# A change to a kernel

A Trainium2 kernel in raw Bass. Each change is traced through the code before it is run; then its result is given, and at the end why.

## The inputs

From the reference program:

~~~python
kernel_name = 'mk_conv_seq_d1_conv_nhwc128_r4_9134ee'
~~~

The reference program's inputs, by name, type and shape:

~~~text
x: float32 [8, 16, 128, 32]
L0_conv_g1: float32 [32]
L0_conv_b1: float32 [32]
L0_conv_qkv_w: float32 [32, 96]
L0_conv_qkv_b: float32 [96]
L0_conv_rpb: float32 [441, 4]
L0_conv_proj_w: float32 [32, 32]
L0_conv_proj_b: float32 [32]
L0_conv_g2: float32 [32]
L0_conv_b2: float32 [32]
L0_conv_fc1_w: float32 [32, 128]
L0_conv_fc1_b: float32 [128]
L0_conv_fc2_w: float32 [128, 32]
L0_conv_fc2_b: float32 [32]
~~~

## The kernel

This version passes the check below. Parts that the changes do not touch are left out, as marked.

~~~python
from contextlib import ExitStack
import concourse.bass as bass
from concourse import mybir
B, H, W, C = 8, 16, 128, 32
HEADS, HD = 4, 8
WH, WW, SHIFT = 4, 32, 2
TOK = WH * WW
GW = W // WW
NG = H // WH
WPI = GW * NG
F = 4 * C
IMG = WPI * C
SCALE = HD ** -0.5
EPS = 1e-5
SLOT_PARTS = ((0, 0, 0, 1, 2, 1), (2, 1, 0, 0, 0, 1))
HIGH, MID, LOW = 0, 1, 2
AUX = 6
NBUF = 3
ROW = GW * 2 * NG * TOK
PAIRS = B * WPI // 2
PPI = WPI // 2
GROUPS = PAIRS // 2
OCTETS = PAIRS // 4
LEAD = 4
AV_LAG = 2
NPROB = 4
_WIDTHS = dict(g1=1, b1=1, qkb=2, qks=1, colscale=128, wqk=256, ident=128,
# ... lines 28 to 32 left out
NPCOL = _at
PSPLIT = PCOL["g2"][0]
def swin_kernel(nc, x, params, rel_i_in, rel_j_in, aux_in, scratch, out):
    fp32, bf16 = mybir.dt.float32, mybir.dt.bfloat16
    ALU, ACT, AX = mybir.AluOpType, mybir.ActivationFunctionType, mybir.AxisListType
    with ExitStack() as ctx:
        def sb(name, shape, dt=fp32):
            return ctx.enter_context(nc.sbuf_tensor(name, shape, dt))
        def sem(name):
            return ctx.enter_context(nc.semaphore(name))
        def two(name):
            return [sem(name + "0"), sem(name + "1")]
        X = sb("X", [128, B * IMG])
        par = sb("par", [128, NPCOL])
        def P(name):
            lo, hi = PCOL[name]
            return par[:, lo:hi]
# ... lines 50 to 72 left out
        xc = sb("xc", [128, 2, IMG])
        sq = sb("sq", [128, 2, IMG])
        yn = sb("yn", [128, 2, IMG])
        yT = sb("yT", [128, 2, 512])
        yT2 = sb("yT2", [128, B, 512])
# ... lines 78 to 83 left out
        rec = sb("rec", [128, 32])
        onorm = sb("onorm", [128, 256])
        onT = sb("onT", [128, 256])
        mT2 = sb("mT2", [128, 512])
        res = sb("res", [128, 2, IMG])
        hT = [t[:, 2, :].bitcast(fp32) for t in (q_rows, k_rows)]
        def psum(name, cols):
            return ctx.enter_context(nc.psum_tensor(name, [128, cols], fp32))
        ps1, ps2, pq = psum("ps1", 1024), psum("ps2", 1024), psum("pq", 1024)
        pav, pch = psum("pav", 512), psum("pch", 512)
        Q0, Q1 = pq[:, 0:512], pq[:, 512:1024]
        FC1 = (ps1, pq, ps2)
        d_x = [sem(f"d_x{b}") for b in range(B)]
        d_par, d_reli, d_relj = two("d_par"), sem("d_reli"), sem("d_relj")
        d_aux = [sem(f"d_aux{i}") for i in range(NBUF)]
        d_scr = [sem("d_scr_hi"), sem("d_scr_mid"), sem("d_scr_lo")]
        d_first = two("d_first")
        d_qk = [sem(f"d_qk{i}") for i in range(NBUF)]
        d_m = two("d_m")
        d_out = two("d_out")
        zero_q, zero_k, va_ready, half_ready = sem("zero_q"), sem("zero_k"), sem("va_ready"), sem("half_ready")
        w_ready, b_ps, b_ready, pb_ps, pb_ready = (sem("w_ready"), sem("b_ps"), sem("b_ready"), sem("pb_ps"),
                                                   sem("pb_ready"))
        ident_ready, reli_ready = sem("ident_ready"), sem("reli_ready")
        relj_hi, relj_rest, relj_mid, relj_ready = sem("relj_hi"), sem("relj_rest"), sem("relj_mid"), sem("relj_ready")
        sum_done, mean_done, xc_done, sq_done = two("sum_done"), two("mean_done"), two("xc_done"), two("sq_done")
        vsum_done, var_done, rstd_done, yn_done = two("vsum_done"), two("var_done"), two("rstd_done"), two("yn_done")
        yTp_done = two("yTp_done")
        yT_done, yT2_done, xpb_done = sem("yT_done"), sem("yT2_done"), sem("xpb_done")
# ... lines 113 to 116 left out
        s2_done, exp_done, av_done = sem("s2_done"), sem("exp_done"), sem("av_done")
# ... lines 118 to 120 left out
        fc1_done, gelu_done, fc2_done = sem("fc1_done"), sem("gelu_done"), sem("fc2_done")
        mT2_done, mlp_done, res_done = sem("mT2_done"), sem("mlp_done"), sem("res_done")
        block = ctx.enter_context(nc.Block())
        def after(eng, s, count):
            if count > 0:
                eng.wait_ge(s, count)
        def first_norm(n):
            return (1, 0) if n == 1 else (0, max(n - 1, 0))
        def second_norm(m):
            return 1, m + 1
        def img(b):
            return X[:, b * IMG:(b + 1) * IMG]
        def per_window(t):
            return t.rearrange("p (n c) -> p n c", c=C)
        def gather_first(eng, part, qk, half):
            eng.wait_ge(d_scr[part], 16)
            eng.wait_ge((zero_q, zero_k)[qk], 1)
            for s in range(6):
                if SLOT_PARTS[qk][s] == part:
                    dst = (q_rows, k_rows)[qk][s:128:8, 0, :].rearrange("p (a n) -> p a n", a=GW)
                    src = scratch[0, part, qk].rearrange("a e n -> e a n")
                    eng.dma_start(dst[:, 2 * half:2 * half + 2], src[:, 2 * half:2 * half + 2]) \
                        .then_inc(d_first[half], 16)
        def window_rows(P_, hh, wi):
            at = ((P_ % PPI // 2 * 2 + hh) * NG + 2 * (P_ % 2) + wi) * TOK
            return slice(at, at + TOK)
        def gathered(n):
            return 16 * (13 * (n // NBUF) + (12 if n % NBUF else 0))
        FIRST = -LEAD
        @block.sync
        def _(sp):
# ... lines 152 to 155 left out
            def aux_rows(i):
                sp.wait_ge(zero_q, i + 1)
                sp.dma_start(q_rows[AUX:128:8, i, :].bitcast(fp32), aux_in[0]).then_inc(d_aux[i], 16)
                sp.wait_ge(zero_k, i + 1)
                sp.dma_start(k_rows[AUX:128:8, i, :].bitcast(fp32), aux_in[1]).then_inc(d_aux[i], 16)
# ... lines 161 to 166 left out
            def scatter(n, part):
                if n > 2:
                    sp.wait_ge(d_qk[(n - 2) % NBUF], gathered(n - 2))
                if n == 2:
                    for half in range(2):
                        sp.wait_ge(d_first[half], 192)
                sp.wait_ge((hi_done, mid_done, lo_done)[part], 2 * n + 2)
                sp.dma_start(scratch[n % 2, part].rearrange("a b e n -> (a b e) n"),
                             parts[:, n % 2, part, :, :].rearrange("p a n -> p (a n)")).then_inc(d_scr[part], 16)
            def gather(n, part, qk):
                sp.wait_ge(d_scr[part], 16 * (n + 1))
                if n >= NBUF:
                    sp.wait_ge(s2_done, PPI * (n - NBUF + 1))
                else:
                    sp.wait_ge((zero_q, zero_k)[qk], n + 1)
                for s in range(6):
                    if SLOT_PARTS[qk][s] == part:
                        dst = (q_rows, k_rows)[qk][s:128:8, n % NBUF, :].rearrange("p (a n) -> p a n", a=GW)
                        src = scratch[n % 2, part, qk].rearrange("a e n -> e a n")
                        sp.dma_start(dst, src).then_inc(d_qk[n % NBUF], 16)
            def clear_max(n):
                sp.wait_ge(s2_done, PPI * (n - NBUF + 1))
                dst = q_rows[AUX:128:32, n % NBUF, :].bitcast(fp32)
                sp.dma_start(dst, aux_in[0, 0:1, :].to_broadcast([4, ROW // 2])).then_inc(d_qk[n % NBUF], 16)
            def send_max(k):
                b, wx = k // GW, k % GW
                for at, t, done in ((AUX, m_hi, mhi_done), (AUX + 32, m_mid, mmid_done)):
                    sp.wait_ge(done, k + 1)
                    sp.dma_start(q_rows[at:128:64, b % NBUF, wx * 1024:(wx + 1) * 1024],
                                 t[:, k % 2, :]).then_inc(d_m[k % 2], 16)
# ... lines 197 to 203 left out
            for p in range(FIRST, PAIRS):
# ... lines 205 to 213 left out
                if s == 1 and b + 4 < B:
                    sp.dma_start(img(b + 4), x[:, (b + 4) * IMG:(b + 5) * IMG]).then_inc(d_x[b + 4], 16)
                if n < B:
                    if s == 3 and n >= NBUF:
                        clear_max(n)
                    if s == 4:
                        scatter(n, HIGH)
                    if s == 5:
                        scatter(n, MID)
                        gather(n, HIGH, 0)
                    if s == 6:
                        scatter(n, LOW)
                        gather(n, HIGH, 1)
                    if s == 7:
                        gather(n, MID, 0)
                        gather(n, MID, 1)
            for m in range(B):
                sp.wait_ge(res_done, m + 1)
                sp.dma_start(out[:, m * IMG:(m + 1) * IMG], res[:, m % 2, :]).then_inc(d_out[m % 2], 16)
            for i in range(2):
                sp.wait_ge(d_out[i], 16 * (B // 2))
        @block.gpsimd
        def _(pool):
            pool.memset(q_rows[:, 0, :].bitcast(fp32), 0.0).then_inc(zero_q, 1)
            pool.memset(neghalf[:], -0.5).then_inc(half_ready, 1)
            pool.memset(va[:], 0.0).then_inc(va_ready, 1)
            pool.wait_ge(va_ready, 1)
            pool.memset(va[:, :, 16:].rearrange("p a (n c) -> p a n c", c=32)[:, :, :, HD:HD + 1],
                        1.0).then_inc(va_ready, 1)
            pool.wait_ge(half_ready, 1)
            def center(t, n):
                i, seq = t
                pool.wait_ge(mean_done[i], seq + 1)
                after(pool, yn_done[i], seq)
                pool.tensor_tensor(per_window(xc[:, i, :]), per_window(img(n)),
                                   mean[:, i, :].unsqueeze(2).to_broadcast([128, WPI, C]),
                                   ALU.subtract).then_inc(xc_done[i], 1)
            def power(t):
                i, seq = t
                pool.wait_ge(var_done[i], seq + 1)
                after(pool, yn_done[i], seq)
                pool.tensor_tensor(rstd[:, i, :], var[:, i, :], neghalf[:], ALU.pow).then_inc(rstd_done[i], 1)
            def scale(t):
                i, seq = t
                pool.wait_ge(rstd_done[i], seq + 1)
                pool.wait_ge(xc_done[i], seq + 1)
                after(pool, yTp_done[i], seq)
                pool.tensor_tensor(per_window(yn[:, i, :]), per_window(xc[:, i, :]),
                                   rstd[:, i, :].unsqueeze(2).to_broadcast([128, WPI, C]),
                                   ALU.mult).then_inc(yn_done[i], 1)
            def low_part(n, hh):
                pool.wait_ge(mid_done, 2 * n + hh + 1)
                after(pool, d_scr[LOW], 16 * (n - 1))
                pool.tensor_tensor(parts[:, n % 2, LOW, hh, :], rest[:, hh, :], parts[:, n % 2, MID, hh, :],
                                   ALU.subtract).then_inc(lo_done, 1)
            def add_proj_bias(b):
                pool.wait_ge(pb_ready, 1)
                pool.wait_ge(xc_done[first_norm(b)[0]], first_norm(b)[1] + 1)
                pool.tensor_tensor(per_window(img(b)), per_window(img(b)),
                                   pb[:].unsqueeze(1).to_broadcast([128, WPI, C]), ALU.add).then_inc(xpb_done, 1)
            power(first_norm(0))
            power(first_norm(1))
            for n in range(2):
                for hh in range(2):
                    low_part(n, hh)
            pool.memset(q_rows[:, 1, :].bitcast(fp32), 0.0).then_inc(zero_q, 1)
            center(first_norm(2), 2)
            power(first_norm(2))
            scale(first_norm(2))
            pool.memset(q_rows[:, 2, :].bitcast(fp32), 0.0).then_inc(zero_q, 1)
            for p in range(0, PAIRS + 1):
                b, s = p // PPI, p % PPI
                n = b + 2
                if s == 0 and 0 <= b - 2 < B:
                    scale(second_norm(b - 2))
                if s == 2 and b < B:
                    add_proj_bias(b)
                if s == 2 and b + 3 < B:
                    center(first_norm(b + 3), b + 3)
                if s == 2 and n < B:
                    low_part(n, 0)
                if s == 4 and b + 3 < B:
                    power(first_norm(b + 3))
                if s == 5 and n < B:
                    low_part(n, 1)
                if s == 5 and 0 <= b - 1 < B:
                    center(second_norm(b - 1), b - 1)
                if s == 6 and b + 3 < B:
                    scale(first_norm(b + 3))
                if s == 7 and 0 <= b - 1 < B:
                    power(second_norm(b - 1))
            i, seq = second_norm(B - 1)
            pool.wait_ge(xc_done[i], seq + 1)
            pool.wait_ge(vsum_done[i], seq)
            pool.tensor_tensor(sq[:, i, :], xc[:, i, :], xc[:, i, :], ALU.mult).then_inc(sq_done[i], 1)
            power(second_norm(B - 1))
            scale(second_norm(B - 1))
        @block.vector
        def _(dve):
            dve.memset(k_rows[:, 0, :].bitcast(fp32), 0.0).then_inc(zero_k, 1)
            def means(t, n):
                i, seq = t
                after(dve, xc_done[i], seq)
                dve.tensor_reduce(ssum[:, i, :], per_window(img(n)), AX.X, ALU.add).then_inc(sum_done[i], 1)
                dve.wait_ge(sum_done[i], seq + 1)
                dve.tensor_scalar(mean[:, i, :], ssum[:, i, :], 1.0 / C, None, ALU.mult).then_inc(mean_done[i], 1)
            def variances(t):
                i, seq = t
                dve.wait_ge(sq_done[i], seq + 1)
                after(dve, rstd_done[i], seq)
                dve.tensor_reduce(vsum[:, i, :], per_window(sq[:, i, :]), AX.X, ALU.add).then_inc(vsum_done[i], 1)
                dve.wait_ge(vsum_done[i], seq + 1)
                dve.tensor_scalar(var[:, i, :], vsum[:, i, :], 1.0 / C, EPS, ALU.mult, ALU.add).then_inc(var_done[i], 1)
            def center(t, n):
                i, seq = t
                dve.wait_ge(mean_done[i], seq + 1)
                after(dve, yn_done[i], seq)
                dve.tensor_tensor(per_window(xc[:, i, :]), per_window(img(n)),
                                  mean[:, i, :].unsqueeze(2).to_broadcast([128, WPI, C]),
                                  ALU.subtract).then_inc(xc_done[i], 1)
            def scale(t):
                i, seq = t
                dve.wait_ge(rstd_done[i], seq + 1)
                dve.tensor_tensor(per_window(yn[:, i, :]), per_window(xc[:, i, :]),
                                  rstd[:, i, :].unsqueeze(2).to_broadcast([128, WPI, C]),
                                  ALU.mult).then_inc(yn_done[i], 1)
            def remainder(n, hh, src):
                after(dve, lo_done, 2 * (n - 1) + hh + 1)
                dve.wait_ge(hi_done, 2 * n + hh + 1)
                dve.scalar_tensor_tensor(rest[:, hh, :], src, qk_bias[:, hh:hh + 1], parts[:, n % 2, HIGH, hh, :],
                                         ALU.add, ALU.subtract).then_inc(rest_done, 1)
            def row_max(j):
                k = j // 2
                if j % 2 == 0:
                    after(dve, mT_done, k - 1)
                dve.wait_ge(s1_done, j + 1)
                dst = negm[:, k % 2].rearrange("p (a g) -> p a g", g=NG)[:, :, 2 * (j % 2):2 * (j % 2) + 2]
                dve.tensor_reduce(dst, ps1[:].rearrange("p (a u n) -> p a u n", u=2, n=TOK), AX.X, ALU.max,
                                  negate=True).then_inc(max_done, 1)
            def middle_max(k):
                dve.wait_ge(mhi_done, k + 1)
                after(dve, d_m[k % 2], 32 * (k // 2))
                dve.tensor_tensor(m_mid[:, k % 2, :], Q1[0:16, 0:TOK], m_hi[:, k % 2, :],
                                  ALU.subtract).then_inc(mmid_done, 1)
            def normalize(q):
                dve.wait_ge(otok_done, q + 1)
                o = pch[:].rearrange("p (n c) -> p n c", c=16)
                after(dve, on_done, q)
                dve.reciprocal(rec[:].unsqueeze(2), o[:, :, HD:HD + 1]).then_inc(rec_done, 1)
                dve.wait_ge(rec_done, q + 1)
                dve.tensor_tensor(onorm[:].rearrange("p (n d) -> p n d", d=HD), o[:, :, 0:HD],
                                  rec[:].unsqueeze(2).to_broadcast([128, 32, HD]), ALU.mult).then_inc(on_done, 1)
            def add_attention(q):
                dve.wait_ge(proj_done, q + 1)
                dve.wait_ge(xpb_done, q // 2 + 1)
                xs = img(q // 2).rearrange("p (g t c) -> p t g c", g=NG, t=GW)[:, 2 * (q % 2):2 * (q % 2) + 2]
                dve.tensor_tensor(xs, xs, pch[:, 0:256].rearrange("p (t g c) -> p t g c", t=2, g=NG),
                                  ALU.add).then_inc(x2_done, 1)
            def mlp_out(m):
                dve.wait_ge(fc2_done, m + 1)
                after(dve, mlp_done, m)
                dve.tensor_scalar(mT2[:], pav[:], P("fc2b"), None, ALU.add).then_inc(mT2_done, 1)
            def add_residual(m):
                dve.wait_ge(mlp_done, m + 1)
                after(dve, d_out[m % 2], 16 * (m // 2))
                dve.tensor_tensor(res[:, m % 2, :], pch[:], img(m), ALU.add).then_inc(res_done, 1)
            dve.wait_ge(d_x[0], 16)
            means(first_norm(0), 0)
            center(first_norm(0), 0)
            dve.wait_ge(d_par[0], 16)
            dve.tensor_tensor(wqk_c[:].rearrange("p (a n) -> p a n", a=2), P("wqk").rearrange("p (a n) -> p a n", a=2),
                              P("colscale").unsqueeze(1).to_broadcast([128, 2, 128]), ALU.mult).then_inc(w_ready, 1)
            dve.wait_ge(w_ready, 1)
            dve.tensor_scalar(wqk[:], wqk_c[:], P("g1"), None, ALU.mult).then_inc(w_ready, 1)
            variances(first_norm(0))
            dve.wait_ge(d_x[1], 16)
            means(first_norm(1), 1)
            center(first_norm(1), 1)
            dve.wait_ge(b_ps, 1)
            dve.scalar_tensor_tensor(qk_bias[:], P("qkb"), P("qks"), ps1[:, 0:2], ALU.mult,
                                     ALU.add).then_inc(b_ready, 1)
            dve.wait_ge(b_ready, 1)
            scale(first_norm(0))
            variances(first_norm(1))
            dve.wait_ge(d_par[1], 16)
            dve.tensor_copy(b1wide[:], P("b1").to_broadcast([128, 128])).then_inc(w_ready, 1)
            dve.tensor_scalar(wv[:], P("wv"), P("g1"), None, ALU.mult).then_inc(w_ready, 1)
            remainder(0, 0, pch[:])
            remainder(0, 1, pav[:])
            scale(first_norm(1))
            dve.tensor_scalar(w1[:], P("w1"), P("g2"), None, ALU.mult).then_inc(w_ready, 1)
            dve.memset(k_rows[:, 1, :].bitcast(fp32), 0.0).then_inc(zero_k, 1)
            dve.wait_ge(b_ps, 2)
            dve.tensor_scalar(v_bias[:], ps1[:, 128:256], P("vb"), None, ALU.add).then_inc(b_ready, 1)
            dve.tensor_tensor(f_bias[:], ps1[:, 256:257], P("fc1b"), ALU.add).then_inc(b_ready, 1)
            for hh in range(2):
                remainder(1, hh, ps2[:, 512 * hh:512 * (hh + 1)])
            dve.wait_ge(pb_ps, 1)
            dve.tensor_tensor(pb[:], ps1[:, 512:512 + C], P("pb"), ALU.add).then_inc(pb_ready, 1)
            def relj_remainder(a):
                dve.wait_ge(relj_hi, a + 1)
                dve.scalar_tensor_tensor(relj32[:, 1024 * a:1024 * (a + 1)], relj_b[:, 1024 * a:1024 * (a + 1)],
                                         P("rsel")[0:96, 0:1], relj32[:, 1024 * a:1024 * (a + 1)], ALU.mult,
                                         ALU.add).then_inc(relj_rest, 1)
            def relj_low(a):
                dve.wait_ge(relj_mid, a + 1)
                dve.scalar_tensor_tensor(relj_b[:, 1024 * a:1024 * (a + 1)], relj_b[:, 1024 * a:1024 * (a + 1)],
                                         P("rsel")[0:96, 1:2], relj32[:, 1024 * a:1024 * (a + 1)], ALU.mult,
                                         ALU.add).then_inc(relj_ready, 1)
            relj32 = prob[0:96, 2:4, :].rearrange("p a n -> p (a n)")
            relj_b = rel_j[0:96].rearrange("p c e h n -> p (c e h n)")
# ... lines 425 to 431 left out
            def copy_oT(q):
                dve.wait_ge(av_done, 4 * q + 4)
                dve.wait_ge(otok_done, q)
                dve.tensor_copy(oT[:], pav[:]).then_inc(oT_done, 1)
            def copy_onT(q):
                dve.wait_ge(onTp_done, q + 1)
                dve.wait_ge(proj_done, q)
                dve.tensor_copy(onT[:], pch[:, 0:256]).then_inc(onT_done, 1)
            for p in range(FIRST, PAIRS):
                b, s = p // PPI, p % PPI
                n = b + 2
                if p % 4 == 0 and 0 <= (p - 8) // 4 < OCTETS:
                    add_attention((p - 8) // 4)
                if s == 1 and 3 <= b + 3 < B:
                    dve.wait_ge(d_x[b + 3], 16)
                    means(first_norm(b + 3), b + 3)
                if p % 4 == 2 and 0 <= (p - 6) // 4 < OCTETS:
                    normalize((p - 6) // 4)
                if p >= 0 and n < B and s in (2, 4):
                    remainder(n, s // 2 - 1, Q0)
                if s == 4 and 0 <= b - 1 < B:
                    dve.wait_ge(x2_done, 2 * b)
                    means(second_norm(b - 1), b - 1)
                if s == 5 and 3 <= b + 3 < B:
                    variances(first_norm(b + 3))
                if s == 7 and 0 <= b - 1 < B:
                    variances(second_norm(b - 1))
                if p % 2 == 0 and 0 <= (p + 2) // 2 < GROUPS:
                    middle_max((p + 2) // 2)
                if 0 <= p + LEAD < PAIRS:
                    row_max(p + LEAD)
                if p == 1:
                    dve.memset(k_rows[:, 2, :].bitcast(fp32), 0.0).then_inc(zero_k, 1)
            add_attention(OCTETS - 2)
            copy_oT(OCTETS - 1)
            normalize(OCTETS - 1)
            copy_onT(OCTETS - 1)
            mlp_out(0)
            add_attention(OCTETS - 1)
            dve.wait_ge(x2_done, OCTETS)
            means(second_norm(B - 1), B - 1)
            center(second_norm(B - 1), B - 1)
            add_residual(0)
            mlp_out(1)
            variances(second_norm(B - 1))
            add_residual(1)
            for m in range(2, B):
                mlp_out(m)
                add_residual(m)
        @block.scalar
        def _(act):
            def square(t):
                i, seq = t
                act.wait_ge(xc_done[i], seq + 1)
                after(act, vsum_done[i], seq)
                act.activation(sq[:, i, :], xc[:, i, :], ACT.Square).then_inc(sq_done[i], 1)
            def copy_yT(n, src):
                i, seq = first_norm(n)
                act.wait_ge(yTp_done[i], seq + 1)
                after(act, vp_done, n - 1)
                act.activation(yT[:, n % 2, :], src, ACT.Copy).then_inc(yT_done, 1)
            def copy_yT2(m, src):
                i, seq = second_norm(m)
                act.wait_ge(yTp_done[i], seq + 1)
                act.activation(yT2[:, m, :], src, ACT.Copy).then_inc(yT2_done, 1)
            def high_part(n, hh, src):
                act.wait_ge(qk_done, 2 * n + hh + 1)
                after(act, d_scr[HIGH], 16 * (n - 1))
                act.activation(parts[:, n % 2, HIGH, hh, :], src, ACT.Identity,
                               bias=qk_bias[:, hh:hh + 1]).then_inc(hi_done, 1)
            def middle_part(n, hh):
                act.wait_ge(rest_done, 2 * n + hh + 1)
                after(act, d_scr[MID], 16 * (n - 1))
                act.activation(parts[:, n % 2, MID, hh, :], rest[:, hh, :], ACT.Copy).then_inc(mid_done, 1)
            def values(n):
                act.wait_ge(vp_done, n + 1)
                after(act, av_done, PPI * (n - 1))
                act.activation(va[:, n % 2, 16:].rearrange("p (n c) -> p n c", c=32)[:, :, 0:HD],
                               Q0.rearrange("p (n c) -> p n c", c=HD), ACT.Copy).then_inc(va_done, 1)
            def high_max(k):
                act.wait_ge(mT_done, k + 1)
                after(act, d_m[k % 2], 32 * (k // 2))
                act.activation(m_hi[:, k % 2, :], Q1[0:16, 0:TOK], ACT.Copy).then_inc(mhi_done, 1)
            def exponential(j):
                act.wait_ge(s2_done, j + 1)
                after(act, av_done, j - NPROB + 1)
                act.activation(prob[:, j % NPROB, :], ps2[:], ACT.Exp).then_inc(exp_done, 1)
            def gelu(m, half):
                act.wait_ge(fc1_done, 2 * m + half + 1)
                after(act, fc2_done, m - 1)
                act.activation(hT[m % 2][:, 1024 * half:1024 * (half + 1)], FC1[(2 * m + half) % 3][:], ACT.Gelu,
                               bias=f_bias[:]).then_inc(gelu_done, 1)
            act.dma_start(par[:, 0:PSPLIT], params[:, 0:PSPLIT]).then_inc(d_par[0], 16)
            relj32 = prob[0:96, 2:4, :].rearrange("p a n -> p (a n)")
# ... lines 526 to 561 left out
            for p in range(FIRST, PAIRS):
# ... lines 563 to 571 left out
                if p % 4 == 3 and 0 <= (p - 7) // 4 < OCTETS:
                    q = (p - 7) // 4
                    act.wait_ge(onTp_done, q + 1)
                    after(act, proj_done, q)
                    act.activation(onT[:], pch[:, 0:256], ACT.Copy).then_inc(onT_done, 1)
                if s == 5 and 1 <= b + 1 < B:
                    values(b + 1)
# ... lines 579 to 581 left out
                    copy_yT2(B - 3, Q0)
                if p % 4 == 1 and 0 <= (p - 5) // 4 < OCTETS:
                    q = (p - 5) // 4
                    act.wait_ge(av_done, 4 * q + 4)
                    after(act, otok_done, q)
                    act.activation(oT[:], pav[:], ACT.Copy).then_inc(oT_done, 1)
                if p % 2 == 0 and 0 <= (p + 2) // 2 < GROUPS:
                    high_max((p + 2) // 2)
                if 0 <= p < PAIRS:
                    exponential(p)
                if s == 3 and 3 <= b + 3 < B:
                    square(first_norm(b + 3))
                if s == 6 and 0 <= b - 1 < B:
                    square(second_norm(b - 1))
            for m in range(B):
                if m >= B - 2:
                    copy_yT2(m, pch[:])
                gelu(m, 0)
                gelu(m, 1)
        @block.tensor
        def _(pe):
            def transpose_first(n, dst):
                i, seq = first_norm(n)
                pe.wait_ge(yn_done[i], seq + 1)
                for g in range(NG):
                    mm = pe.transpose(dst[:, 128 * g:128 * (g + 1)], yn[:, i, 128 * g:128 * (g + 1)], P("ident"))
                mm.then_inc(yTp_done[i], 1)
            def transpose_second(m, dst):
                i, seq = second_norm(m)
                pe.wait_ge(yn_done[i], seq + 1)
                for g in range(NG):
                    mm = pe.transpose(dst[:, 128 * g:128 * (g + 1)], yn[:, i, 128 * g:128 * (g + 1)], P("ident"))
                mm.then_inc(yTp_done[i], 1)
            def project_qk(n, hh, dst):
                pe.wait_ge(yT_done, n + 1)
                pe.matmul(dst, wqk[:, 128 * hh:128 * (hh + 1)], yT[:, n % 2, :], start=True,
                          stop=True).then_inc(qk_done, 1)
            def project_v(n):
                for g in range(NG):
                    mm = pe.matmul(Q0[:, 128 * g:128 * (g + 1)], yT[:, n % 2, 128 * g:128 * (g + 1)], wv[:],
                                   start=True, stop=True)
                mm.then_inc(vp_done, 1)
            def transpose_max(k):
                pe.wait_ge(max_done, 2 * k + 2)
                if k:
                    pe.wait_ge(mmid_done, k)
                else:
                    pe.wait_ge(yT_done, 2)
                pe.transpose(Q1[0:16, 0:TOK], negm[:, k % 2, :], P("ident")).then_inc(mT_done, 1)
            def bias_s1(j):
                after(pe, max_done, j)
                for e in range(2):
                    for c in range(GW):
                        pe.matmul(ps1[32 * c:32 * (c + 1), 512 * e:512 * (e + 1)], ident_b[:, 32 * c:32 * (c + 1)],
                                  rel_i[:, e].unsqueeze(2).to_broadcast([128, 2, 2, TOK]), start=True, stop=False)
            def scores_s1(j):
                b = j // PPI
                if b == 0 and j % 4 == 0:
                    pe.wait_ge(d_first[j // 4], 192)
                if j % PPI == 0 and b < NBUF:
                    pe.wait_ge(d_aux[b], 32)
                if j % PPI == 0 and b:
                    pe.wait_ge(d_qk[b % NBUF], gathered(b))
                for hh in range(2):
                    for wi in range(2):
                        rows = window_rows(j, hh, wi)
                        at = 256 * hh + 128 * wi
                        for e in range(2):
                            mm = pe.matmul(ps1[:, 512 * e + at:512 * e + at + TOK],
                                           q_rows[64 * e:64 * e + 64, b % NBUF, rows],
                                           k_rows[64 * e:64 * e + 64, b % NBUF, rows],
                                           start=False, stop=hh == 1 and wi == 1)
                mm.then_inc(s1_done, 1)
            def bias_s2(j):
                if j == 0:
                    pe.wait_ge(rest_done, 4)
                    pe.wait_ge(relj_ready, 1)
                    pe.wait_ge(ident_ready, 2)
                after(pe, exp_done, j)
                for e in range(2):
                    for c in range(GW):
                        pe.matmul(ps2[32 * c:32 * (c + 1), 512 * e:512 * (e + 1)], id3_b[0:96, :],
                                  rel_j[0:96, c, e].unsqueeze(2).to_broadcast([96, 2, 2, TOK]),
                                  start=True, stop=False)
            def scores_s2(j):
                b, k = j // PPI, j // 2
                if j % 2 == 0:
                    pe.wait_ge(d_m[k % 2], 32 * (k // 2 + 1))
                for hh in range(2):
                    for wi in range(2):
                        rows = window_rows(j, hh, wi)
                        at = 256 * hh + 128 * wi
                        for e in range(2):
                            mm = pe.matmul(ps2[:, 512 * e + at:512 * e + at + TOK],
                                           k_rows[64 * e:64 * e + 64, b % NBUF, rows],
                                           q_rows[64 * e:64 * e + 64, b % NBUF, rows],
                                           start=False, stop=hh == 1 and wi == 1)
                mm.then_inc(s2_done, 1)
            def weighted_values(j):
                b = j // PPI
                if j % PPI == 0:
                    pe.wait_ge(va_done, b + 1)
                if j % 4 == 0:
                    after(pe, oT_done, j // 4)
                if j == 0:
                    pe.wait_ge(rest_done, 2)
                pe.wait_ge(exp_done, j + 1)
                for wi in range(2):
                    g, wx = 2 * (j % 2) + wi, j % PPI // 2
                    for h in range(HEADS):
                        at = 16 * (1 - wi) + ((g * GW + wx) * HEADS + h) * 32
                        src = (h % 2) * 512 + (h // 2) * 256 + wi * 128
                        mm = pe.matmul(pav[32 * h:32 * (h + 1), 128 * (j % 4):128 * (j % 4 + 1)],
                                       va[:, b % 2, at:at + 32], prob[:, j % NPROB, src:src + 128],
                                       start=wi == 0, stop=wi == 1)
                mm.then_inc(av_done, 1)
            def fc1(m):
                pe.wait_ge(yT2_done, m + 1)
                if m == 0:
                    pe.wait_ge(max_done, PAIRS)
                    pe.wait_ge(mmid_done, GROUPS)
                    pe.wait_ge(yT2_done, B - 2)
                else:
                    pe.wait_ge(gelu_done, 2 * m - 1)
                if m == 1:
                    pe.wait_ge(exp_done, PAIRS)
                for wx in range(GW):
                    bank = FC1[(2 * m + wx // 2) % 3][:, 512 * (wx % 2):512 * (wx % 2 + 1)]
                    mm = pe.matmul(bank, w1[32 * wx:32 * (wx + 1), :], yT2[32 * wx:32 * (wx + 1), m, :], start=True,
                                   stop=True)
                    if wx % 2 == 1:
                        mm.then_inc(fc1_done, 1)
            def fc2(m):
                pe.wait_ge(gelu_done, 2 * m + 2)
                if m == 0:
                    pe.wait_ge(oT_done, OCTETS)
                else:
                    pe.wait_ge(mT2_done, m)
                for wx in range(GW):
                    mm = pe.matmul(pav[32 * wx:32 * (wx + 1), :], P("w2"), hT[m % 2][:, 512 * wx:512 * (wx + 1)],
                                   start=True, stop=True)
                mm.then_inc(fc2_done, 1)
            def transpose_out(m):
                pe.wait_ge(mT2_done, m + 1)
                if m == 0:
                    pe.wait_ge(x2_done, OCTETS)
                after(pe, res_done, m)
                if m in (3, 5):
                    pe.wait_ge(yT2_done, B - 1 if m == 3 else B)
                for g in range(NG):
                    mm = pe.transpose(pch[:, 128 * g:128 * (g + 1)], mT2[:, 128 * g:128 * (g + 1)], P("ident"))
                mm.then_inc(mlp_done, 1)
            pe.wait_ge(w_ready, 1)
            for hh in range(2):
                mm = pe.matmul(ps1[:, hh:hh + 1], wqk_c[:, 128 * hh:128 * (hh + 1)], P("b1"), start=True, stop=True)
            mm.then_inc(b_ps, 1)
            transpose_first(0, Q0)
            pe.wait_ge(w_ready, 2)
            project_qk(0, 0, pch[:])
            project_qk(0, 1, pav[:])
            transpose_first(1, Q1)
            pe.wait_ge(w_ready, 4)
            pe.wait_ge(b_ready, 1)
            pe.matmul(ps1[:, 128:256], P("wv"), b1wide[:], start=True, stop=True)
            pe.matmul(ps1[:, 256:257], P("w1")[0:32, :], P("b2")[0:32, :], start=True, stop=True).then_inc(b_ps, 1)
            project_qk(1, 0, ps2[:, 0:512])
            project_qk(1, 1, ps2[:, 512:1024])
            project_v(0)
            pe.wait_ge(b_ready, 2)
            pe.matmul(ps1[:, 512:512 + C], v_bias[:], P("wpb"), start=True, stop=True).then_inc(pb_ps, 1)
            pe.wait_ge(reli_ready, 1)
            pe.wait_ge(ident_ready, 1)
            pe.wait_ge(b_ready, 3)
            pe.wait_ge(pb_ready, 1)
            def tokens_first(q):
                pe.wait_ge(oT_done, q + 1)
                after(pe, x2_done, q)
                for u in range(4):
                    mm = pe.transpose(pch[:, 128 * u:128 * (u + 1)], oT[:, 128 * u:128 * (u + 1)], P("ident"))
                mm.then_inc(otok_done, 1)
            def channels_first(q):
                pe.wait_ge(on_done, q + 1)
                for t in range(2):
                    mm = pe.transpose(pch[:, 128 * t:128 * (t + 1)], onorm[:, 128 * t:128 * (t + 1)], P("ident"))
                mm.then_inc(onTp_done, 1)
            def project_out(q):
                pe.wait_ge(onT_done, q + 1)
                for t in range(2):
                    mm = pe.matmul(pch[:, 128 * t:128 * (t + 1)], onT[:, 128 * t:128 * (t + 1)], P("wp"),
                                   start=True, stop=True)
                mm.then_inc(proj_done, 1)
            for p in range(FIRST, PAIRS):
                b, s = p // PPI, p % PPI
# ... lines 775 to 791 left out
                if s == 5 and 1 <= b + 1 < B:
                    if n < B:
                        pe.wait_ge(rest_done, 2 * n + 2)
                    else:
                        pe.wait_ge(yT2_done, b - 2)
                    project_v(b + 1)
                if s == 7 and 0 <= b - 2 < B - 3:
                    pe.wait_ge(va_done, min(b + 2, B))
                    transpose_second(b - 2, Q0)
                if p == PAIRS - 5:
                    pe.wait_ge(yT2_done, B - 3)
                    transpose_second(B - 3, Q0)
                if 0 <= p - AV_LAG < PAIRS:
                    weighted_values(p - AV_LAG)
                if 0 <= p < PAIRS:
                    bias_s2(p)
                if p % 2 == 0 and 0 <= (p + 2) // 2 < GROUPS:
                    transpose_max((p + 2) // 2)
                if 0 <= p + LEAD < PAIRS:
                    bias_s1(p + LEAD)
                if 0 <= p < PAIRS:
                    scores_s2(p)
                if 0 <= p + LEAD < PAIRS:
                    scores_s1(p + LEAD)
            fc1(0)
            project_out(OCTETS - 2)
            weighted_values(PAIRS - 2)
            weighted_values(PAIRS - 1)
            fc1(1)
            tokens_first(OCTETS - 1)
            fc2(0)
            channels_first(OCTETS - 1)
            project_out(OCTETS - 1)
            fc1(2)
            transpose_out(0)
            fc2(1)
            fc1(3)
            transpose_out(1)
            fc2(2)
            fc1(4)
            transpose_out(2)
            pe.wait_ge(res_done, 3)
            transpose_second(B - 2, pch)
            fc2(3)
            fc1(5)
            transpose_out(3)
            fc2(4)
            fc1(6)
            transpose_out(4)
            pe.wait_ge(res_done, 5)
            transpose_second(B - 1, pch)
            fc2(5)
            fc1(7)
            transpose_out(5)
            fc2(6)
            transpose_out(6)
            fc2(7)
            transpose_out(7)
def _to_tokens(x):
    import numpy as np
    x = np.roll(x, (-SHIFT, -SHIFT), axis=(1, 2))
    x = x.reshape(B, NG, WH, GW, WW, C).transpose(2, 4, 0, 1, 3, 5)
    return np.ascontiguousarray(x.reshape(TOK, B * IMG))
def _from_tokens(y):
    import numpy as np
    y = y.reshape(WH, WW, B, NG, GW, C).transpose(2, 3, 0, 4, 1, 5).reshape(B, H, W, C)
    return np.ascontiguousarray(np.roll(y, (SHIFT, SHIFT), axis=(1, 2)))
def _pack(p):
    import numpy as np
    a = np.zeros((128, NPCOL), np.float32)
    def put(name, v):
        lo, hi = PCOL[name]
        a[:, lo:hi] = v
    def part(name):
        lo, hi = PCOL[name]
        return a[:, lo:hi]
    for n, k in (("g1", "g1"), ("b1", "b1"), ("g2", "g2"), ("b2", "b2"), ("fc2b", "fc2_b")):
        put(n, np.tile(p[k], GW)[:, None])
    put("fc1b", p["fc1_b"][:, None])
    scale = np.repeat([SCALE, 1.0], 64).astype(np.float32)
    put("qks", scale[:, None])
    put("colscale", scale[None, :])
    put("vb", np.tile(p["qkv_b"][2 * C:], GW)[:, None])
    put("pb", p["proj_b"][None, :])
    put("ident", np.eye(128, dtype=np.float32))
    put("w1", np.tile(p["fc1_w"], (GW, 1)))
    put("w2", p["fc2_w"])
    put("id3", np.tile(np.eye(32, dtype=np.float32), (4, 1)))
# ... lines 880 to 891 left out
    for wx in range(GW):
# ... lines 893 to 899 left out
def _rel(rpb):
    import numpy as np
    t = rpb.T.reshape(2, 2, 2 * WH - 1, 2 * WW - 1)
    y, xx = np.divmod(np.arange(TOK), WW)
    dy, dx = y[:, None] - y[None, :] + WH - 1, xx[:, None] - xx[None, :] + WW - 1
    full = t[:, :, dy, dx]
    by_i = full.transpose(2, 1, 0, 3)
    by_j = full.transpose(3, 1, 0, 2)
    by_j = by_j.reshape(GW, 32, 2, 2, TOK).transpose(1, 0, 2, 3, 4)
    return [np.ascontiguousarray(by_i.reshape(TOK, 512)), np.ascontiguousarray(by_j.reshape(32, 2048))]
# ... lines 910 to 915 left out
    for wx in range(GW):
# ... lines 917 to 924 left out
    both = np.stack([q, k]).reshape(2, 16, ROW)
# ... lines 926 to 928 left out
def kernel(**inputs):
# ... lines 930 to 936 left out
    ins = [nc.dram_tensor(k, v.shape, mybir.dt.float32, kind="ExternalInput").ap() for k, v in arrays.items()]
    scratch = nc.dram_tensor("slots", (2, 3, 2, GW, 16, 1024), mybir.dt.bfloat16, kind="Internal").ap()
    out = nc.dram_tensor("y_tok", (TOK, B * IMG), mybir.dt.float32, kind="ExternalOutput").ap()
# ... lines 940 to 943 left out
~~~

## The check

Each version is built for the chip and then run in the instruction-level simulator with its race detector on. The run must end, and the outputs must be finite and agree with the reference within bounds. A version can fail by a data race, a semaphore race, a deadlock, NaN or inf, wrong values, a read of memory that it has not written, or a refusal by the build. The simulator fills memory that was never written with NaN and refuses most reads of bytes that still belong to an earlier tile.

## Change 1, to the kernel above

~~~diff
--- before.py
+++ after.py
@@ -227,11 +227,15 @@
                     if s == 7:
                         gather(n, MID, 0)
                         gather(n, MID, 1)
-            for m in range(B):
+            for m in range(B - 1):
                 sp.wait_ge(res_done, m + 1)
                 sp.dma_start(out[:, m * IMG:(m + 1) * IMG], res[:, m % 2, :]).then_inc(d_out[m % 2], 16)
-            for i in range(2):
-                sp.wait_ge(d_out[i], 16 * (B // 2))
+            for half in range(2):
+                sp.wait_ge(res_done, B + half)
+                sp.dma_start(out[:, (B - 1) * IMG + 256 * half:(B - 1) * IMG + 256 * (half + 1)],
+                             res[:, 1, 256 * half:256 * (half + 1)]).then_inc(d_out[1], 16)
+            sp.wait_ge(d_out[0], 16 * (B // 2))
+            sp.wait_ge(d_out[1], 16 * (B // 2 + 1))
         @block.gpsimd
         def _(pool):
             pool.memset(q_rows[:, 0, :].bitcast(fp32), 0.0).then_inc(zero_q, 1)
@@ -284,7 +288,7 @@
             for p in range(0, PAIRS + 1):
                 b, s = p // PPI, p % PPI
                 n = b + 2
-                if s == 0 and 0 <= b - 2 < B:
+                if s == 0 and 0 <= b - 2 < B - 2:
                     scale(second_norm(b - 2))
                 if s == 2 and b < B:
                     add_proj_bias(b)
@@ -296,7 +300,7 @@
                     power(first_norm(b + 3))
                 if s == 5 and n < B:
                     low_part(n, 1)
-                if s == 5 and 0 <= b - 1 < B:
+                if s == 5 and 0 <= b - 1 < B - 2:
                     center(second_norm(b - 1), b - 1)
                 if s == 6 and b + 3 < B:
                     scale(first_norm(b + 3))
@@ -369,14 +373,23 @@
                 xs = img(q // 2).rearrange("p (g t c) -> p t g c", g=NG, t=GW)[:, 2 * (q % 2):2 * (q % 2) + 2]
                 dve.tensor_tensor(xs, xs, pch[:, 0:256].rearrange("p (t g c) -> p t g c", t=2, g=NG),
                                   ALU.add).then_inc(x2_done, 1)
-            def mlp_out(m):
-                dve.wait_ge(fc2_done, m + 1)
+            def mlp_out(m, lo=0, hi=512):
+                dve.wait_ge(fc2_done, m + 1 + lo // 256)
                 after(dve, mlp_done, m)
-                dve.tensor_scalar(mT2[:], pav[:], P("fc2b"), None, ALU.add).then_inc(mT2_done, 1)
-            def add_residual(m):
-                dve.wait_ge(mlp_done, m + 1)
+                dve.tensor_scalar(mT2[:, lo:hi], pav[:, lo:hi], P("fc2b"), None, ALU.add).then_inc(mT2_done, 1)
+            def add_residual(m, lo=0, hi=512):
+                dve.wait_ge(mlp_done, m + 1 + lo // 256)
                 after(dve, d_out[m % 2], 16 * (m // 2))
-                dve.tensor_tensor(res[:, m % 2, :], pch[:], img(m), ALU.add).then_inc(res_done, 1)
+                dve.tensor_tensor(res[:, m % 2, lo:hi], pch[:, lo:hi], img(m)[:, lo:hi], ALU.add).then_inc(res_done, 1)
+            def copy_yT2(m, src):
+                i, seq = second_norm(m)
+                dve.wait_ge(yTp_done[i], seq + 1)
+                dve.tensor_copy(yT2[:, m, :], src).then_inc(yT2_done, 1)
+            def square(t):
+                i, seq = t
+                dve.wait_ge(xc_done[i], seq + 1)
+                after(dve, vsum_done[i], seq)
+                dve.tensor_tensor(sq[:, i, :], xc[:, i, :], xc[:, i, :], ALU.mult).then_inc(sq_done[i], 1)
             dve.wait_ge(d_x[0], 16)
             means(first_norm(0), 0)
             center(first_norm(0), 0)
@@ -452,10 +465,16 @@
                 if s == 4 and 0 <= b - 1 < B:
                     dve.wait_ge(x2_done, 2 * b)
                     means(second_norm(b - 1), b - 1)
+                    if b == B - 1:
+                        center(second_norm(b - 1), b - 1)
+                        square(second_norm(b - 1))
+                        variances(second_norm(b - 1))
                 if s == 5 and 3 <= b + 3 < B:
                     variances(first_norm(b + 3))
-                if s == 7 and 0 <= b - 1 < B:
+                if s == 7 and 0 <= b - 1 < B - 2:
                     variances(second_norm(b - 1))
+                if s == 7 and b == B - 1:
+                    scale(second_norm(b - 1))
                 if p % 2 == 0 and 0 <= (p + 2) // 2 < GROUPS:
                     middle_max((p + 2) // 2)
                 if 0 <= p + LEAD < PAIRS:
@@ -463,21 +482,28 @@
                 if p == 1:
                     dve.memset(k_rows[:, 2, :].bitcast(fp32), 0.0).then_inc(zero_k, 1)
             add_attention(OCTETS - 2)
+            copy_yT2(B - 2, ps2[:, 0:512])
             copy_oT(OCTETS - 1)
             normalize(OCTETS - 1)
+            mlp_out(0)
             copy_onT(OCTETS - 1)
-            mlp_out(0)
             add_attention(OCTETS - 1)
             dve.wait_ge(x2_done, OCTETS)
             means(second_norm(B - 1), B - 1)
             center(second_norm(B - 1), B - 1)
+            mlp_out(1)
             add_residual(0)
-            mlp_out(1)
             variances(second_norm(B - 1))
             add_residual(1)
-            for m in range(2, B):
+            for m in range(2, B - 1):
                 mlp_out(m)
                 add_residual(m)
+                if m == B - 4:
+                    copy_yT2(B - 1, ps2[:, 0:512])
+            for half in range(2):
+                mlp_out(B - 1, 256 * half, 256 * (half + 1))
+            for half in range(2):
+                add_residual(B - 1, 256 * half, 256 * (half + 1))
         @block.scalar
         def _(act):
             def square(t):
@@ -591,11 +617,9 @@
                     exponential(p)
                 if s == 3 and 3 <= b + 3 < B:
                     square(first_norm(b + 3))
-                if s == 6 and 0 <= b - 1 < B:
+                if s == 6 and 0 <= b - 1 < B - 2:
                     square(second_norm(b - 1))
             for m in range(B):
-                if m >= B - 2:
-                    copy_yT2(m, pch[:])
                 gelu(m, 0)
                 gelu(m, 1)
         @block.tensor
@@ -704,7 +728,7 @@
                 else:
                     pe.wait_ge(gelu_done, 2 * m - 1)
                 if m == 1:
-                    pe.wait_ge(exp_done, PAIRS)
+                    pe.wait_ge(yT2_done, B - 1)
                 for wx in range(GW):
                     bank = FC1[(2 * m + wx // 2) % 3][:, 512 * (wx % 2):512 * (wx % 2 + 1)]
                     mm = pe.matmul(bank, w1[32 * wx:32 * (wx + 1), :], yT2[32 * wx:32 * (wx + 1), m, :], start=True,
@@ -717,18 +741,18 @@
                     pe.wait_ge(oT_done, OCTETS)
                 else:
                     pe.wait_ge(mT2_done, m)
-                for wx in range(GW):
-                    mm = pe.matmul(pav[32 * wx:32 * (wx + 1), :], P("w2"), hT[m % 2][:, 512 * wx:512 * (wx + 1)],
-                                   start=True, stop=True)
-                mm.then_inc(fc2_done, 1)
-            def transpose_out(m):
-                pe.wait_ge(mT2_done, m + 1)
+                parts_of = ((0, 512),) if m < B - 1 else ((0, 256), (256, 512))
+                for lo, hi in parts_of:
+                    for wx in range(GW):
+                        mm = pe.matmul(pav[32 * wx:32 * (wx + 1), lo:hi], P("w2"),
+                                       hT[m % 2][:, 512 * wx + lo:512 * wx + hi], start=True, stop=True)
+                    mm.then_inc(fc2_done, 1)
+            def transpose_out(m, first=0, last=NG):
+                pe.wait_ge(mT2_done, m + 1 + first // 2)
                 if m == 0:
                     pe.wait_ge(x2_done, OCTETS)
                 after(pe, res_done, m)
-                if m in (3, 5):
-                    pe.wait_ge(yT2_done, B - 1 if m == 3 else B)
-                for g in range(NG):
+                for g in range(first, last):
                     mm = pe.transpose(pch[:, 128 * g:128 * (g + 1)], mT2[:, 128 * g:128 * (g + 1)], P("ident"))
                 mm.then_inc(mlp_done, 1)
             pe.wait_ge(w_ready, 1)
@@ -801,6 +825,8 @@
                 if p == PAIRS - 5:
                     pe.wait_ge(yT2_done, B - 3)
                     transpose_second(B - 3, Q0)
+                if p == PAIRS - 2:
+                    fc1(0)
                 if 0 <= p - AV_LAG < PAIRS:
                     weighted_values(p - AV_LAG)
                 if 0 <= p < PAIRS:
@@ -813,40 +839,40 @@
                     scores_s2(p)
                 if 0 <= p + LEAD < PAIRS:
                     scores_s1(p + LEAD)
-            fc1(0)
             project_out(OCTETS - 2)
             weighted_values(PAIRS - 2)
+            pe.wait_ge(exp_done, PAIRS)
+            transpose_second(B - 2, ps2)
             weighted_values(PAIRS - 1)
+            tokens_first(OCTETS - 1)
             fc1(1)
-            tokens_first(OCTETS - 1)
             fc2(0)
             channels_first(OCTETS - 1)
+            fc1(2)
             project_out(OCTETS - 1)
-            fc1(2)
+            fc2(1)
             transpose_out(0)
-            fc2(1)
             fc1(3)
             transpose_out(1)
             fc2(2)
             fc1(4)
             transpose_out(2)
-            pe.wait_ge(res_done, 3)
-            transpose_second(B - 2, pch)
             fc2(3)
             fc1(5)
             transpose_out(3)
             fc2(4)
             fc1(6)
             transpose_out(4)
-            pe.wait_ge(res_done, 5)
-            transpose_second(B - 1, pch)
+            pe.wait_ge(gelu_done, 2 * (B - 2))
+            transpose_second(B - 1, ps2)
             fc2(5)
+            transpose_out(5)
             fc1(7)
-            transpose_out(5)
             fc2(6)
             transpose_out(6)
             fc2(7)
-            transpose_out(7)
+            for half in range(2):
+                transpose_out(B - 1, 2 * half, 2 * half + 2)
 def _to_tokens(x):
     import numpy as np
     x = np.roll(x, (-SHIFT, -SHIFT), axis=(1, 2))
~~~

### Trace

**Step 1. The hunks.** Constants: B=8, PPI=8, PAIRS=64, GROUPS=32, OCTETS=16, IMG=512, `second_norm(m)`=(1, m+1), `FC1`=(ps1, pq, ps2).
- SP: image 7 is stored in two 256-column halves; touches `res_done`, `d_out`.
- Pool: loop `scale` and `center` of the second norm stop at m=5.
- DVE helpers: `mlp_out`, `add_residual` take `lo:hi` of `pav`, `pch`, `mT2`, `res`; new `copy_yT2`, `square`.
- DVE loop: center, square, variances for m=6 at p=60, scale at p=63.
- DVE tail: reordered; `copy_yT2(6)`, `copy_yT2(7)` from `ps2[:, 0:512]`; image 7 in halves.
- ACT: `square` stops at m=5; tail `copy_yT2` removed.
- `fc1(1)` waits `yT2_done` 7 instead of `exp_done` 64.
- `fc2(7)` and `transpose_out(7)` in halves; `yT2_done` waits in `transpose_out` removed.
- `fc1(0)` moves to p=62.
- PE tail: reordered; `transpose_second(6)`, `(7)` write `ps2`.

**Step 2. Norm for m=6 (slot 1, seq 7) on DVE.** At p=60, `means` waits `xc_done[1]` 7 (Pool center of m=5, p=53). `center` waits `mean_done` 8 and `yn_done` 7 (Pool scale of m=5, p=56, since 5 < 6). `square` waits `xc_done` 8 and `vsum_done` 7 (variances of m=5, p=55). `variances` waits `sq_done` 8: one for image 1, six for m=0..5, the eighth from DVE. Pool's `power(second_norm(6))` stays at p=63 and waits `var_done` 8, `yn_done` 7. All counts are reached. Both inputs of `square` are SBUF from partition 0, which is legal.

**Step 3. DVE `scale` has no `yTp_done` wait.** Can it overwrite `yn[:, 1]` while `transpose_second(5, Q0)` reads it? That transpose is issued at PE p=59, before `scores_s1(63)` of the same trip. DVE's `row_max(63)` at p=59 waits `s1_done` 64. The Trainium skill's page "TensorE: Matmul & The Clock Gate" states that matmuls start and end in program order, so the transpose has ended. The read of `xc` follows DVE's own wait on `xc_done` 8 in `square`. `dve.wait_ge(s1_done, j + 1)` closes the question.

**Step 4. Pool tail, seq 8.** p=64 no longer scales. The tail waits `xc_done` 9, `vsum_done` 8; `power(7)` waits `yn_done` 8 (DVE's scale); `scale(7)` waits `yTp_done[1]` 8, given by `transpose_second(6, ps2)`. No count is lost.

**Step 5. `fc1(0)` at p=62.** It writes ps1 (wx 0, 1) and pq (wx 2, 3). `max_done` 64 comes at DVE p=59, so ps1 is free. `mmid_done` 32 comes at p=60 and follows `mhi_done` 32, so Q1 is free. `yT2_done` 6 frees Q0; the trip at which ACT runs `copy_yT2(B - 3, Q0)` is in left-out lines, as are PE lines 775 to 791. The printed trips 62 and 63 write neither buffer: `bias_s1` needs p+4 < 64, `transpose_max` needs k < 32, and b−2=5 is not below 5.

**Step 6. ps2 as transpose target.** `pe.wait_ge(exp_done, PAIRS)` precedes `transpose_second(6, ps2)`, so the last exponential has read ps2. DVE copies after `yTp_done` 8 and raises `yT2_done` to 7; `fc1(1)` writes ps2 (half 2) only after that wait, which also inherits the removed `exp_done` wait. The seventh increment follows ACT's sixth, since `fc1(0)` waited for 6 before the transpose. For m=7: ps2 holds halves 2, 5, 8, 11, 14; `gelu_done` 12 covers half 11; `fc1(6)` writes halves 12 (ps1) and 13 (pq); `fc1(7)` waits `yT2_done` 8 before half 14. The removed waits in `transpose_out` guarded `pch`, which these transposes no longer use.

**Step 7. Tail order, cycles.**
- `tokens_first(15)` needs `oT_done` 16, `x2_done` 15: DVE `add_attention(14)`, `copy_yT2(6)`, `copy_oT(15)`, all fed by earlier PE work.
- `mlp_out(0)` needs `fc2(0)`, which precedes `channels_first(15)`; `copy_onT(15)` then feeds `project_out(15)`.
- `fc2(1)` waits `mT2_done` 1; `transpose_out(0)` waits `x2_done` 16; `mlp_out(1)` waits `fc2_done` 2 and `mlp_done` 1 before overwriting `mT2`.
- `transpose_out(1)` waits `res_done` 1 before overwriting `pch`.
- `copy_yT2(7)` sits after `add_residual(4)`; its transpose precedes `fc2(5)` on PE; `transpose_out(5)` needs `mT2_done` 6, which follows.

Every wait has its producer earlier on the other queue, so no cycle forms.

**Step 8. Counts of the halves.** `fc2_done` reaches 8, then 9; `mlp_out(7, 0, 256)` waits 8, `mlp_out(7, 256, 512)` waits 9. `mT2_done` 8, 9 match `m + 1 + first // 2`. `mlp_done` 8, 9 and `res_done` 8, 9 match likewise. `d_out[0]`: m=0, 2, 4, 6 give 64. `d_out[1]`: m=1, 3, 5 and two halves give 80 = 16·5. The wait for 48 is first passed before either half is stored. By address, each half is ordered.

**Step 9. The halves by bank.** `pav` is `psum("pav", 512)` in fp32: 2048 bytes per partition, one bank. `fc2(7)` issues four matmuls into `pav[32*wx:32*(wx+1), 0:256]`, increments `fc2_done` to 8, then issues four into columns 256:512 with no wait in between. DVE's `mlp_out(7, 0, 256)` is released by `fc2_done` 8 and reads `pav[:, 0:256]` on all 128 partitions. Does anything hold that read until the second group ends, or the second group until the read ends? The other wait is `mlp_done` 7, from `transpose_out(6)`, earlier on PE. PE's only waits in `fc2(7)` are `gelu_done` 16 and `mT2_done` 7, both ahead of the first group. Nothing orders the two. The Trainium skill's page "PSUM — Partial Sum Buffer" states that two engines on one bank and quadrant collide even at disjoint columns, and that guarding must go by bank and quadrant, not by address. Here every quadrant is shared. The `start=True` of the second group clears only bits, so the data of the first half is not lost.

**Step 10. The same pattern in `pch`.** `pch` is also one bank. `transpose_out(7, 0, 2)` raises `mlp_done` to 8; `add_residual(7, 0, 256)` reads `pch[:, 0:256]`. `transpose_out(7, 2, 4)` writes `pch[:, 256:512]` after `mT2_done` 9 and `res_done` 7, neither of which covers that read (`res_done` 8). The DVE read does not wait for `mlp_done` 9. A second unordered write and read in one bank follows.

**Step 11. Weighing.** Steps 2 to 8 close on printed lines, apart from what rests on left-out lines, such as the unprinted trip of ACT's `copy_yT2(B - 3)` and part of the PE loop. Two faults remain, both missing an order on every schedule. First met is PE writing `pav[:, 256:512]` against DVE reading `pav[:, 0:256]` in `fc2(7)`; second is the same pairing on `pch`. The bytes are disjoint, so a pass would need a detector that looks at addresses only. The forecast is a data race, a PSUM bank conflict on `pav`.

Verdict before the run: it fails with a data race (chance of passing: 14 in 100).

### Result

The version failed with a data race.

~~~text
PsumBankConflict: PSUM bank conflict (core 0): DVE READ(pav) and the earlier PE WRITE(pav) both use PSUM bank 6, partitions 0-31, and nothing orders them: the earlier instruction is PE instruction #2930 and engine DVE is only synchronized with PE instructions through #2929.
Prior Instruction I-5480 :  PE Matmult out=[dt.float32@pav_set+256:[[512, 32], [1, 256]]] in=[dt.float32@k_rows_set+4352:[[6144, 128], [1, 256]], dt.float32@par_set+972:[[1036, 128], [1, 32]]] start_tensor_calc=True stop_tensor_calc=True tile_size=(128, 32) tile_position=(0, 0) 
Current Instruction I-1391 : DVE TensorScalarPtr wait:S[mlp_done]>=7 out=[dt.float32@mT2_set:[[512, 128], [1, 256]]] in=[dt.float32@pav_set:[[512, 128], [1, 256]], dt.float32@par_set+520:[[1036, 128], [1, 1]]] op0=AluOpType.add reverse0=False op1=AluOpType.bypass reverse1=False apply_transpose=False is_tensor_scalar_addr=False is_scalar_tensor_tensor=False is_tensor_tensor_scan=False negate_second_output=False  update:S[mT2_done]++1
~~~

## Trying a fix

Step 9 found this fault: PE #2930 is the first `pav` matmul of columns 256:512, while the DVE read, `mlp_out(7, 0, 256)`, is synchronized through #2929. Step 10's `pch` twin remains latent. Second halves need other banks, which keeps the split; `gelu_done` 16 frees `Q0` and `Q1`.

~~~diff
--- before.py
+++ after.py
@@ -377,9 +377,11 @@
                 dve.wait_ge(fc2_done, m + 1 + lo // 256)
                 after(dve, mlp_done, m)
-                dve.tensor_scalar(mT2[:, lo:hi], pav[:, lo:hi], P("fc2b"), None, ALU.add).then_inc(mT2_done, 1)
+                src = Q0 if lo else pav
+                dve.tensor_scalar(mT2[:, lo:hi], src[:, lo:hi], P("fc2b"), None, ALU.add).then_inc(mT2_done, 1)
             def add_residual(m, lo=0, hi=512):
                 dve.wait_ge(mlp_done, m + 1 + lo // 256)
                 after(dve, d_out[m % 2], 16 * (m // 2))
-                dve.tensor_tensor(res[:, m % 2, lo:hi], pch[:, lo:hi], img(m)[:, lo:hi], ALU.add).then_inc(res_done, 1)
+                src = Q1 if lo else pch
+                dve.tensor_tensor(res[:, m % 2, lo:hi], src[:, lo:hi], img(m)[:, lo:hi], ALU.add).then_inc(res_done, 1)
             def copy_yT2(m, src):
                 i, seq = second_norm(m)
@@ -745,5 +747,6 @@
                 for lo, hi in parts_of:
                     for wx in range(GW):
-                        mm = pe.matmul(pav[32 * wx:32 * (wx + 1), lo:hi], P("w2"),
+                        dst = Q0 if lo else pav
+                        mm = pe.matmul(dst[32 * wx:32 * (wx + 1), lo:hi], P("w2"),
                                        hT[m % 2][:, 512 * wx + lo:512 * wx + hi], start=True, stop=True)
                     mm.then_inc(fc2_done, 1)
@@ -754,5 +757,6 @@
                 after(pe, res_done, m)
                 for g in range(first, last):
-                    mm = pe.transpose(pch[:, 128 * g:128 * (g + 1)], mT2[:, 128 * g:128 * (g + 1)], P("ident"))
+                    dst = Q1 if first else pch
+                    mm = pe.transpose(dst[:, 128 * g:128 * (g + 1)], mT2[:, 128 * g:128 * (g + 1)], P("ident"))
                 mm.then_inc(mlp_done, 1)
             pe.wait_ge(w_ready, 1)
~~~

The second halves now use `Q0` and `Q1`, so neither first-half DVE read shares a bank with the PE write that follows. `fc2(7)` waits for `gelu_done` 16, after ACT's last read of `pq`; no count changes. The remaining risk is a fault hidden behind the first, such as a count shared by the two stores of image 7. The printed waits appear to order those, so a pass is likely. Chance of passing: 88 in 100.

The patched version passed the check.

The run confirms that the patched version is free of the reported conflict; it was not run on a chip. The patch cures the fault and adds no wait: the halves of image 7 stay split, and only their banks differ. It gives up no printed overlap. The `Q1` hunks mend the `pch` pair of step 10, which no run tested alone. No further printed place needs the change.

## Why change 1 failed

The deciding rule is in the Trainium skill's page "PSUM — Partial Sum Buffer": two engines on one bank and quadrant collide even at disjoint columns. Before the change, `fc2(7)` raised `fc2_done` once, after all four full-width matmuls, and `transpose_out(7)` raised `mlp_done` once, after its last transpose. By that page a chip raises `PSUM_COLLISION` and can read wrong data when the two accesses overlap; not run on a chip.

The trace in hindsight. Step 9 decided it, and its expected pair is the one reported. Step 5 rested on left-out lines for the trip of `copy_yT2(B - 3, Q0)` and for part of the PE loop; the patched version leaves those lines alone and passes, so that doubt closes for the simulator. Step 11's doubt about a detector that looks at addresses only is settled: it tracks banks. Step 10's `pch` conflict was not reported, since the run stopped at `pav`; the patched version removes it by sending the second transposed half to `Q1`.

To carry over. When a PSUM result is split into column halves so that a reader starts on the first half while TensorE writes the second, compute the bank of each half; if both lie in one 2 KiB bank on the same quadrants, the reader's wait must cover the later write, the later write must wait for the read, or the halves need separate banks.
